# A change to a kernel

A Trainium2 kernel in Tile. Each change is traced through the code before it is run; then its result is given, and at the end why.

## The inputs

From the reference program:

~~~python
kernel_name = 'mk_recurrent_d1_jaxref_r4_cca3bb'
_drawn_inputs = setup_inputs
def setup_inputs(seed: int=0):
    np.random.seed(seed)
    _w = jnp.asarray
    def _L0_attn_setup():
        import jax, jax.numpy as jnp
        import numpy as np
        BATCH, SEQ, D_MODEL, N_HEADS, D_HEAD = (2, 512, 512, 16, 128)
        ATTN_SCALE = np.sqrt(D_HEAD).astype(np.float32)
        IGNORE = jnp.float32(-100000.0)
        key = jax.random.key(seed)
        ks = jax.random.split(key, 5)
        init = 1.0 / np.sqrt(D_MODEL)
        return {'x': jax.random.normal(ks[0], (BATCH, SEQ, D_MODEL), jnp.float32), 'W_Q': jax.random.normal(ks[1], (N_HEADS, D_MODEL, D_HEAD), jnp.float32) * init, 'W_K': jax.random.normal(ks[2], (N_HEADS, D_MODEL, D_HEAD), jnp.float32) * init, 'W_V': jax.random.normal(ks[3], (N_HEADS, D_MODEL, D_HEAD), jnp.float32) * init, 'W_O': jax.random.normal(ks[4], (N_HEADS, D_HEAD, D_MODEL), jnp.float32) * init, 'b_Q': jnp.zeros((N_HEADS, D_HEAD), jnp.float32), 'b_K': jnp.zeros((N_HEADS, D_HEAD), jnp.float32), 'b_V': jnp.zeros((N_HEADS, D_HEAD), jnp.float32), 'b_O': jnp.zeros((D_MODEL,), jnp.float32)}
    _L0_attn_in = _L0_attn_setup()
    def _L0_ffn_setup():
        import jax, jax.numpy as jnp
        import numpy as np
        HIDDEN = 512
        INTER = 1408
        B, S = (2, 512)
        def _ternary(key, shape):
            return jax.random.randint(key, shape, -1, 2).astype(jnp.float32)
        key = jax.random.key(seed)
        ks = jax.random.split(key, 7)
        x = jax.random.normal(ks[0], (B, S, HIDDEN), dtype=jnp.float32)
        gate_w = _ternary(ks[1], (INTER, HIDDEN))
        up_w = _ternary(ks[2], (INTER, HIDDEN))
        down_w = _ternary(ks[3], (HIDDEN, INTER))
        gate_s = jax.random.uniform(ks[4], (INTER,), minval=0.01, maxval=0.1, dtype=jnp.float32)
        up_s = jax.random.uniform(ks[5], (INTER,), minval=0.01, maxval=0.1, dtype=jnp.float32)
        down_s = jax.random.uniform(ks[6], (HIDDEN,), minval=0.01, maxval=0.1, dtype=jnp.float32)
        return {'x': x, 'gate_w': gate_w, 'up_w': up_w, 'down_w': down_w, 'gate_s': gate_s, 'up_s': up_s, 'down_s': down_s}
    _L0_ffn_in = _L0_ffn_setup()
    _d = {'L0_attn_x': _L0_attn_in['x'], 'L0_attn_W_Q': _L0_attn_in['W_Q'], 'L0_attn_W_K': _L0_attn_in['W_K'], 'L0_attn_W_V': _L0_attn_in['W_V'], 'L0_attn_W_O': _L0_attn_in['W_O'], 'L0_attn_b_Q': _L0_attn_in['b_Q'], 'L0_attn_b_K': _L0_attn_in['b_K'], 'L0_attn_b_V': _L0_attn_in['b_V'], 'L0_attn_b_O': _L0_attn_in['b_O'], 'L0_ffn_gate_w': _L0_ffn_in['gate_w'], 'L0_ffn_up_w': _L0_ffn_in['up_w'], 'L0_ffn_down_w': _L0_ffn_in['down_w'], 'L0_ffn_gate_s': _L0_ffn_in['gate_s'], 'L0_ffn_up_s': _L0_ffn_in['up_s'], 'L0_ffn_down_s': _L0_ffn_in['down_s']}
    _x0 = _d['L0_attn_x']
    _d['L0_attn_x'] = jax.random.normal(jax.random.fold_in(jax.random.key(seed), 1), (4, 512, 512), dtype=_x0.dtype)
    del _x0
    return _d
def setup_inputs(seed=0):
    import zlib
    import numpy as np
    out = dict(_drawn_inputs(seed))
    spreads = {'L0_attn_b_Q': (0.0, 0.315),
     'L0_attn_b_K': (0.0, 0.8),
     'L0_attn_b_V': (0.0, 0.1),
     'L0_attn_b_O': (0.0, 0.1)}
    factors = {}
    for name, (base, spread) in spreads.items():
        noise = np.random.default_rng([zlib.crc32(name.encode()), seed]).standard_normal(out[name].shape)
        drawn = base * np.exp(spread * noise) if base else spread * noise
        out[name] = jnp.asarray(drawn.astype(out[name].dtype))
    for name, factor in factors.items():
        out[name] = (out[name] * factor).astype(out[name].dtype)
    return out
~~~

## The kernel

This version passes the check below.

~~~python
import math
from contextlib import ExitStack
import concourse.bass as bass
import concourse.tile as tile
from concourse import mybir
from concourse.bass import ts
from concourse.masks import make_causal_mask, make_identity
from concourse._compat import with_exitstack
F32 = mybir.dt.float32
F32R = mybir.dt.float32r
I32 = mybir.dt.int32
AF = mybir.ActivationFunctionType
ALU = mybir.AluOpType
AX = mybir.AxisListType
PSUM = bass.MemoryType.PSUM
P = 128
HG = 2
IGNORE = -100000.0
EPS = 1e-5
BIG = 3.0e38
WARM = 24
LOW_BITS = (1 << 12) - 1
class Split:
    def __init__(self, hi, lo):
        self.hi, self.lo = hi, lo
    def __getitem__(self, at):
        return Split(self.hi[at], self.lo[at])
    @property
    def hi32(self):
        return self.hi.bitcast(F32)
@with_exitstack
def kernel_body(
    ctx: ExitStack,
    tc: tile.TileContext,
    x: bass.AP,
    w_q: bass.AP,
    w_k: bass.AP,
    w_v: bass.AP,
    w_o: bass.AP,
    consts: bass.AP,
    b_o: bass.AP,
    gate_w: bass.AP,
    up_w: bass.AP,
    down_w: bass.AP,
    down_s: bass.AP,
    out: bass.AP,
):
    nc = tc.nc
    B, S, D = x.shape
    H, E = w_o.shape[0], w_o.shape[1]
    NF = gate_w.shape[0]
    ND = D // P
    NT = S // P
    NG = H // HG
    SCALE = 1.0 / math.sqrt(E)
    const = ctx.enter_context(tc.tile_pool(name="const", bufs=1))
    keep = ctx.enter_context(tc.tile_pool(name="keep", bufs=1))
    dram = ctx.enter_context(tc.tile_pool(name="dram", bufs=1, space=bass.MemoryType.DRAM))
    xnT = [
        Split(
            keep.tile([P, ND, S], F32R, name=f"xh{b}", tag=f"xh{b}"),
            keep.tile([P, ND, S], F32R, name=f"xl{b}", tag=f"xl{b}"),
        )
        for b in range(B)
    ]
    acc_d = [
        [dram.tile([P, D], F32, name=f"acc{b}_{t}", tag=f"acc{b}_{t}") for t in range(NT)]
        for b in range(B)
    ]
    def mm3(ps, a, b, first, last):
        nc.tensor.matmul(ps, a.hi, b.lo, start=first, stop=False)
        nc.tensor.matmul(ps, a.hi, b.hi, start=False, stop=False)
        nc.tensor.matmul(ps, a.lo, b.hi, start=False, stop=last)
    with ExitStack() as at:
        lnp = at.enter_context(tc.tile_pool(name="lnp", bufs=NT))
        small = at.enter_context(tc.tile_pool(name="small", bufs=8))
        rawp = at.enter_context(tc.tile_pool(name="rawp", bufs=4))
        wqkp = at.enter_context(tc.tile_pool(name="wqkp", bufs=2))
        wvop = at.enter_context(tc.tile_pool(name="wvop", bufs=1))
        qkp = at.enter_context(tc.tile_pool(name="qkp", bufs=1))
        vp = at.enter_context(tc.tile_pool(name="vp", bufs=2 * NT))
        pp = at.enter_context(tc.tile_pool(name="pp", bufs=1))
        zp = at.enter_context(tc.tile_pool(name="zp", bufs=HG + 1))
        ap = at.enter_context(tc.tile_pool(name="ap", bufs=4))
        ps_st = at.enter_context(tc.tile_pool(name="ps_st", bufs=3, space=PSUM))
        ps_mm = at.enter_context(tc.tile_pool(name="ps_mm", bufs=5, space=PSUM))
        x_in = {}
        def load_x(b, t):
            xt = lnp.tile([P, D], F32, name="xt", tag="xt")
            nc.sync.dma_start(out=xt, in_=x[b, ts(t, P), :])
            x_in[b, t] = xt
        ident = const.tile([P, P], F32, name="ident")
        mask = const.tile([P, S], F32, name="mask")
        eps = const.tile([P, 1], F32, name="eps")
        def load_const(src, shape, name):
            t = const.tile(shape, F32, name=name)
            nc.gpsimd.dma_start(out=t, in_=src)
            return t
        load_on = [nc.sync]
        def stage(src, name):
            r = rawp.tile([P, D], F32, name=name, tag="raw")
            load_on[0].dma_start(out=r, in_=src)
            return r
        def split_w(dst, raw):
            nc.scalar.copy(dst.hi, raw)
            nc.gpsimd.tensor_tensor(dst.lo, raw, dst.hi32, ALU.subtract)
        def flat(s):
            return Split(s.hi.rearrange("p c e -> p (c e)"), s.lo.rearrange("p c e -> p (c e)"))
        def weight(pool, shape, name, tag):
            return Split(
                pool.tile(shape, F32R, name=name + "h", tag=tag + "h"),
                pool.tile(shape, F32R, name=name + "l", tag=tag + "l"),
            )
        wq, wk, wv, wo = {}, {}, {}, {}
        pending = []
        def split_pending(n):
            for due, dst, raw in [p for p in pending if p[0] <= n]:
                split_w(dst, raw)
            pending[:] = [p for p in pending if p[0] > n]
        def prepare(due, dst, src, name):
            pending.append((due, dst, stage(src, name)))
        def prepare_qk(h, due, due_k=None):
            for d, src, n, when in ((wq, w_q, "wq", due), (wk, w_k, "wk", due_k or due)):
                d[h] = weight(wqkp, [P, ND, E], f"{n}{h}", n)
                prepare(when, flat(d[h]), src[h].rearrange("p c e -> p (c e)"), f"{n}r{h}")
        def prepare_v(g, due):
            wv[g] = weight(wvop, [P, ND, HG * E], f"wv{g}", "wv")
            half = ND // 2
            for i in range(2):
                c = slice(i * half, (i + 1) * half)
                src = w_v[g][:, c, :].rearrange("p c e -> p (c e)")
                prepare(due, flat(wv[g][:, c, :]), src, f"wvr{g}_{i}")
        def prepare_o(g, due):
            wo[g] = weight(wvop, [P, HG, D], f"wo{g}", "wo")
            for i in range(HG):
                prepare(due, wo[g][:, i, :], w_o[g * HG + i], f"wor{g}_{i}")
        xn_of, lo_of = {}, {}
        mv_of, ln_of = {}, {}
        def ln_stats(b, tt):
            mv = small.tile([P, len(tt), 2], F32, name="mv")
            for k, t in enumerate(tt):
                st = small.tile([P, 6], F32, name="st")
                nc.vector.bn_stats(out=st, in_=x_in[b, t])
                nc.vector.bn_aggr(out=mv[:, k, :], in_=st)
            mv_of[b, tuple(tt)] = mv
        def ln_sd(b, tt):
            mv = mv_of.pop((b, tuple(tt)))
            sd = small.tile([P, len(tt)], F32, name="sd")
            nc.scalar.activation(sd, mv[:, :, 1], AF.Sqrt, bias=eps)
            for k, t in enumerate(tt):
                ln_of[b, t] = mv[:, k, :], sd[:, k : k + 1]
        def table(func):
            nc.scalar.activation(small.tile([P, 1], F32, name="junk"), eps, func)
        def warm_up():
            junk = ps_st.tile([P, NT, P], F32, name="warm", tag="st")
            for k in range(WARM):
                nc.tensor.transpose(junk[:, k % NT, :], ident, ident)
        def ln_normalize(b, t):
            xt = x_in.pop((b, t))
            mv, sd = ln_of.pop((b, t))
            rstd = small.tile([P, 1], F32, name="rstd")
            nc.vector.reciprocal(rstd, sd)
            xn = lnp.tile([P, D], F32, name="xn")
            nc.vector.tensor_scalar(xn, xt, mv[:, 0:1], rstd, ALU.subtract, ALU.mult)
            xn_of[b, t] = xn
        def ln_transpose(b, t):
            xn = xn_of.pop((b, t))
            pool, tag = ((ps_st, "st"), (ps_mm, "mm"))[t % 2]
            tr = pool.tile([P, ND, P], F32, name="tr", tag=tag)
            for c in range(ND):
                nc.tensor.transpose(tr[:, c, :], xn[:, ts(c, P)], ident)
            to = xnT[b][:, :, ts(t, P)]
            nc.scalar.copy(to.hi, tr)
            lo_of[b, t] = lambda: nc.vector.tensor_tensor(to.lo, tr, to.hi32, ALU.subtract)
        def ln_low(b, t):
            lo_of.pop((b, t))()
        v_of = {}
        def project_v(g, b, t):
            ps = ps_mm.tile([P, HG * E], F32, name="psv", tag="mm")
            for c in range(ND):
                mm3(ps, xnT[b][:, c, ts(t, P)], wv[g][:, c, :], c == 0, c == ND - 1)
            v = weight(vp, [P, HG * E], f"v{g}_{b}_{t}", "v")
            nc.scalar.copy(v.hi, ps)
            nc.vector.tensor_tensor(v.lo, ps, v.hi32, ALU.subtract)
            v_of.setdefault((g, b), []).append(v)
        def project(b, h, w, bias, name, parts=1):
            ps = ps_mm.tile([P, S], F32, name="ps" + name, tag="mm")
            both = qkp.tile([P, 2, S], F32R, name=name, tag=name)
            q = Split(both[:, 0, :], both[:, 1, :])
            q.both = both
            for k in range(parts):
                at_ = ts(k, S // parts)
                for c in range(ND):
                    mm3(ps[:, at_], w[:, c, :], xnT[b][:, c, at_], c == 0, c == ND - 1)
                yield
                nc.scalar.activation(
                    q.hi[:, at_], ps[:, at_], AF.Identity, bias=bias[:, h : h + 1]
                )
                nc.vector.scalar_tensor_tensor(
                    q.lo[:, at_], ps[:, at_], bias[:, h : h + 1], q.hi32[:, at_],
                    ALU.add, ALU.subtract,
                )
            yield q
        PACK = ((3,), (2,), (1, 0))
        Q = 32
        NQ = P // Q
        NS = NT * (NT + 1) // 2
        row = [t * (t + 1) // 2 * P for t in range(NT)]
        slot = [j * NT - j * (j - 1) // 2 for j in range(NT)]
        def softmax(qT, kT):
            p = pp.tile([P, NS * P], F32, name="p", tag="p")
            of = [p[:, row[t] : row[t] + (t + 1) * P] for t in range(NT)]
            nmax = {}
            for pack in PACK:
                sc = ps_st.tile([P, S], F32, name="sc", tag="st")
                at_ = 0
                where = {}
                for t in pack:
                    n = (t + 1) * P
                    where[t] = sc[:, at_ : at_ + n]
                    if t > 0:
                        mm3(where[t], qT[:, ts(t, P)], kT[:, :n], True, True)
                    at_ += n
                if 0 in pack:
                    two = sc[:, at_ - P : at_ + P]
                    nc.tensor.matmul(two, qT.hi[:, :P], kT.both[:, :, :P], start=True, stop=False)
                    nc.tensor.matmul(where[0], qT.lo[:, :P], kT.hi[:, :P], start=False, stop=True)
                for t in pack:
                    n = (t + 1) * P
                    add = mask[:, S - n :]
                    if t == 0:
                        add = small.tile([P, P], F32, name="add", bufs=1)
                        nc.vector.tensor_tensor(add, two[:, P:], mask[:, S - P :], ALU.add)
                    nmax[t] = small.tile([P, 1], F32, name="nmax", bufs=8)
                    nc.vector.tensor_tensor_reduce(
                        out=of[t],
                        in0=where[t],
                        in1=add,
                        scale=-SCALE,
                        scalar=BIG,
                        op0=ALU.add,
                        op1=ALU.min,
                        accum_out=nmax[t],
                    )
            for pack in PACK:
                for t in pack:
                    tot = small.tile([P, 1], F32, name="tot", bufs=8)
                    rtot = small.tile([P, 1], F32, name="rtot", bufs=8)
                    nc.scalar.activation(
                        of[t], of[t], AF.Exp, bias=nmax[t], scale=-1.0, accum_out=tot
                    )
                    nc.vector.reciprocal(rtot, tot)
                    nc.gpsimd.tensor_scalar(of[t], of[t], rtot, 1.0, ALU.mult, ALU.mult)
            return of
        def turn_p(of):
            sq = pp.tile([P, NQ, NS, Q], F32, name="sq", tag="sq")
            for pack in PACK:
                for t in pack:
                    for j in range(0, t + 1, 2):
                        n = min(2, t + 1 - j)
                        s0 = slot[j] + t - j
                        step = slot[j + 1] + t - j - 1 - s0 if n > 1 else 1
                        src = of[t][:, j * P : (j + n) * P]
                        dst = sq[:, :, s0 : s0 + (n - 1) * step + 1 : step, :]
                        nc.vector.transpose(
                            dst.rearrange("p a s i -> p s a i"),
                            src.rearrange("p (s a i) -> p s a i", s=n, i=Q),
                        )
            by_query = dram.tile([NQ, Q, NQ, NS * Q], F32, name="turn", tag="turn", bufs=2)
            nc.sync.dma_start(
                out=by_query.rearrange("b j a s -> (b j) (a s)"),
                in_=sq.rearrange("p a s i -> p (a s i)"),
            )
            raw = pp.tile([P, NQ, NS * Q], F32, name="ptr", tag="ptr", bufs=2)
            for a in range(NQ):
                nc.sync.dma_start(
                    out=raw[ts(a, Q)], in_=by_query[:, :, a, :].rearrange("b j s -> j b s")
                )
            return raw
        def split_p(raw):
            pt = weight(pp, [P, NS, P], "pt", "pt")
            half = NQ // 2
            for k in range(0, NQ, half):
                src = raw[:, k : k + half].rearrange("p b (s i) -> p b s i", i=Q)
                def dst(part):
                    return part[:, :, k * Q : (k + half) * Q].rearrange(
                        "p s (b i) -> p b s i", i=Q
                    )
                nc.scalar.copy(dst(pt.hi), src)
                nc.vector.tensor_tensor(dst(pt.lo), src, dst(pt.hi32), ALU.subtract)
            return pt
        def transpose_p(of):
            pt = weight(pp, [P, NS, P], "pt", "pt")
            pairs = [(j, t) for j in range(NT) for t in range(j, NT)]
            for s0 in range(0, NS, NT):
                n = min(NT, NS - s0)
                tr = ps_st.tile([P, n, P], F32, name="trp", tag="st")
                for k in range(n):
                    j, t = pairs[s0 + k]
                    nc.tensor.transpose(tr[:, k, :], of[t][:, ts(j, P)], ident)
                to = pt[:, s0 : s0 + n, :]
                nc.scalar.copy(to.hi, tr)
                nc.vector.tensor_tensor(to.lo, tr, to.hi32, ALU.subtract)
            return pt
        def attend(h, pt, vs):
            z = ps_mm.tile([P, NT, P], F32, name="z", tag="mm")
            for j in range(NT):
                c = slice(slot[j], slot[j] + NT - j)
                mm3(z[:, j:, :], vs[j][:, ts(h % HG, E)], pt[:, c, :], j == 0, j == NT - 1)
            zT = weight(zp, [P, NT, P], f"z{h}", "z")
            bias = bv_sb[:, h : h + 1]
            nc.scalar.activation(zT.hi, z, AF.Identity, bias=bias)
            nc.vector.scalar_tensor_tensor(zT.lo, z, bias, zT.hi32, ALU.add, ALU.subtract)
            return zT
        acc_in = {}
        def load_acc(g, b, t, a=None):
            if g > 0:
                if a is None:
                    a = ap.tile([P, D], F32, name="a", tag="a")
                nc.scalar.dma_start(out=a, in_=acc_d[b][t])
                acc_in[b, t] = a
        def project_out(g, b, t, zTs):
            ps = ps_mm.tile([P, D], F32, name="pso", tag="mm")
            for i in range(HG):
                mm3(ps, zTs[i][:, t, :], wo[g][:, i, :], i == 0, i == HG - 1)
            if g == 0:
                a = ap.tile([P, D], F32, name="a", tag="a")
                nc.vector.tensor_tensor(a, ps, bo_bc, ALU.add)
            else:
                a = acc_in.pop((b, t))
                nc.vector.tensor_tensor(a, ps, a, ALU.add)
            nc.sync.dma_start(out=acc_d[b][t], in_=a)
        def small_const():
            t = const.tile([P, 3 * H + 2 * NF], F32, name="consts")
            nc.scalar.dma_start(out=t, in_=consts)
            parts, at_ = [], 0
            for n in (H, H, H, NF, NF):
                parts.append(t[:, at_ : at_ + n])
                at_ += n
            return parts
        n_ffn = 3 * NF
        bits = const.tile([P, D], I32, name="bits")
        looks, looking = list(range(n_ffn)), []
        def load_look():
            if looks:
                k = looks.pop(0)
                src = (gate_w, up_w, down_w)[k % 3][k // 3]
                if k % 3 < 2:
                    src = src.rearrange("p c i -> p (c i)")
                raw = lnp.tile([P, D], F32, name=f"look{k}", tag="xt")
                nc.scalar.dma_start(out=raw, in_=src)
                looking.append(raw)
        def look():
            if looking:
                raw = looking.pop(0)
                nc.vector.tensor_tensor(bits, bits, raw.bitcast(I32), ALU.bitwise_or)
        def low_bits():
            nc.vector.tensor_single_scalar(bits, bits, LOW_BITS, ALU.bitwise_and)
            low = const.tile([P, 1], F32, name="low")
            nc.vector.tensor_reduce(low, bits, AX.X, ALU.max)
            return low
        def any_of(low):
            tot = ps_mm.tile([1, 1], F32, name="lows", tag="mm")
            nc.tensor.matmul(tot, low, ones, start=True, stop=True)
            got = const.tile([1, 1], I32, name="inexact")
            nc.vector.tensor_copy(got, tot)
            return got
        with tc.manual_schedule():
            nc.gpsimd.memset(eps, EPS)
            for t in range(NT):
                load_x(0, t)
            prepare_qk(0, -4, -3)
            prepare_v(0, -2)
            bq_sb, bk_sb, bv_sb, gs_sb, us_sb = small_const()
            table(AF.Sqrt)
            make_identity(nc, ident)
            warm_up()
            nc.gpsimd.memset(bits, 0)
            ones = const.tile([P, 1], F32, name="ones")
            nc.gpsimd.memset(ones, 1.0)
            nc.gpsimd.memset(mask, 0.0)
            make_causal_mask(nc, mask[:, S - P :], mask_val=IGNORE / SCALE)
            ln_stats(0, [0])
            ln_sd(0, [0])
            ln_stats(0, [1])
            ln_sd(0, [1])
            ln_normalize(0, 0)
            split_pending(-4)
            ln_transpose(0, 0)
            ln_stats(0, [2])
            ln_sd(0, [2])
            ln_normalize(0, 1)
            ln_low(0, 0)
            split_pending(-3)
            ln_transpose(0, 1)
            ln_low(0, 1)
            q_of = project(0, 0, wq[0], bq_sb, "q", 2)
            k_of = project(0, 0, wk[0], bk_sb, "k", 2)
            next(q_of)
            split_pending(-2)
            prepare_qk(1, -1)
            ln_stats(0, [3])
            ln_sd(0, [3])
            ln_normalize(0, 2)
            ln_transpose(0, 2)
            ln_normalize(0, 3)
            ln_low(0, 2)
            ln_transpose(0, 3)
            next(k_of)
            ln_low(0, 3)
            next(q_of)
            next(k_of)
            split_pending(-1)
            table(AF.Exp)
            qT = next(q_of)
            kT = next(k_of)
            for t in range(NT):
                load_x(1, t)
            bo_bc = load_const(b_o.broadcast_to([P, D]), [P, D], "bo_bc")
            ds_bc = load_const(down_s.broadcast_to([P, D]), [P, D], "ds_bc")
            project_v(0, 0, 0)
            load_on[0] = nc.scalar
            heads = [(g, b, i) for g in range(NG) for b in range(B) for i in range(HG)]
            zs = {}
            inexact, before, raw = None, None, None
            def attend_last(before, pt):
                g, b, i = before
                zs.setdefault((g, b), []).append(attend(g * HG + i, pt, v_of[g, b]))
            for n, (g, b, i) in enumerate(heads):
                h = g * HG + i
                nxt = heads[n + 1] if n + 1 < len(heads) else None
                gb = g * B + b
                prev = divmod(gb - 1, B) if gb > 0 else None
                ln_next = g == 0 and i == 0 and b + 1 < B
                ln_b = None
                if g == 0 and (b, i) == (0, 0):
                    ln_b = 1
                if g == 0 and i == HG - 1 and b + 2 < B:
                    ln_b = b + 2
                def fill(ks):
                    for t in ks:
                        if i == 0 and not (n == 0 and t == 0):
                            project_v(g, b, t)
                        if i == HG - 1 and prev is not None:
                            project_out(*prev, t, zs[prev])
                if n == 1:
                    pt = split_p(raw)
                of = softmax(qT, kT)
                split_pending(n)
                look()
                half = NT // 2 if nxt is not None else NT - 1
                fill(range(0, half))
                if prev is not None:
                    cut = NT // 2 if n + HG < len(heads) else NT - 1
                    for t in range(cut) if i == 0 else range(cut, NT):
                        load_acc(*prev, t)
                if nxt is None:
                    for k, tag in enumerate(("wvh", "wvl")):
                        two = wvop.tile([P, 2, D], F32, name=f"a_last{k}", tag=tag)
                        for t in range(2):
                            load_acc(g, b, 2 * k + t, two[:, t, :])
                per_g = B * HG
                if (b, i) == (0, HG - 1):
                    prepare_o(g, n + 1)
                if g + 1 < NG:
                    if (b, i) == (1, HG - 1):
                        prepare_qk((g + 1) * HG, (g + 1) * per_g - 2)
                    if (b, i) == (2, HG - 1):
                        prepare_v(g + 1, (g + 1) * per_g - 1)
                    if (b, i) == (B - 1, 0):
                        prepare_qk((g + 1) * HG + 1, (g + 1) * per_g - 1)
                if g > 0:
                    load_look()
                if nxt is not None:
                    raw_next = turn_p(of)
                if n > 1:
                    pt = split_p(raw)
                if nxt is not None:
                    if ln_b is not None and n != 1:
                        ln_stats(ln_b, range(NT))
                    nh = nxt[0] * HG + nxt[2]
                    *_, qT = project(nxt[1], nh, wq[nh], bq_sb, "q")
                    if n == 0:
                        ln_sd(ln_b, range(NT))
                        table(AF.Exp)
                    if ln_next:
                        for t in range(NT):
                            ln_normalize(b + 1, t)
                if nxt is not None:
                    *_, kT = project(nxt[1], nh, wk[nh], bk_sb, "k")
                    raw = raw_next
                if before is not None:
                    attend_last(before, pt)
                if n == 1:
                    ln_stats(ln_b, range(NT))
                if ln_b is not None and n > 0:
                    ln_sd(ln_b, range(NT))
                    table(AF.Exp)
                if ln_next:
                    fill(range(half, NT))
                    for t in range(NT):
                        ln_transpose(b + 1, t)
                        ln_low(b + 1, t)
                    if b + 2 < B:
                        for t in range(NT):
                            load_x(b + 2, t)
                if nxt is None:
                    pt = transpose_p(of)
                if not ln_next:
                    fill(range(half, NT))
                before = g, b, i
                if n == len(heads) - 4:
                    assert not looks and not looking
                    low = low_bits()
                if n == len(heads) - 3:
                    inexact = any_of(low)
            last = (NG - 1, B - 1)
            zs[last].append(attend(H - 1, pt, v_of[last]))
            for t in range(NT):
                project_out(*last, t, zs[last])
    def ffn(exact):
        with ExitStack() as ff:
            fraw = None if exact else ff.enter_context(tc.tile_pool(name="fraw", bufs=2))
            fw = ff.enter_context(tc.tile_pool(name="fw", bufs=6 if exact else 2))
            wdp = ff.enter_context(tc.tile_pool(name="wdp", bufs=1))
            hp = ff.enter_context(tc.tile_pool(name="hp", bufs=NF + 1))
            fp = ff.enter_context(tc.tile_pool(name="fp", bufs=2))
            fa = ff.enter_context(tc.tile_pool(name="fa", bufs=NT if exact else 2))
            ps_g = ff.enter_context(tc.tile_pool(name="ps_g", bufs=2, space=PSUM))
            ps_d = ff.enter_context(tc.tile_pool(name="ps_d", bufs=2, space=PSUM))
            def fsplit(pool, shape, name, tag):
                return Split(
                    pool.tile(shape, F32R, name=name + "h", tag=tag + "h"),
                    pool.tile(shape, F32R, name=name + "l", tag=tag + "l"),
                )
            def fweight(pool, src, name, tag):
                hi = pool.tile([P, D], F32R, name=name + "h", tag=tag + "h")
                if exact:
                    nc.gpsimd.dma_start(out=hi, in_=src)
                    return Split(hi, None)
                lo = pool.tile([P, D], F32R, name=name + "l", tag=tag + "l")
                raw = fraw.tile([P, D], F32, name="r" + name, tag="fraw")
                nc.sync.dma_start(out=raw, in_=src)
                nc.scalar.copy(hi, raw)
                nc.vector.tensor_tensor(lo, raw, hi.bitcast(F32), ALU.subtract)
                return Split(hi, lo)
            def mm(ps, acts, w, weights_stay, first, last):
                pairs = [(acts.lo, w.hi), (acts.hi, w.hi)]
                if not exact:
                    pairs.append((acts.hi, w.lo))
                for k, (a, b) in enumerate(pairs):
                    l, r = (b, a) if weights_stay else (a, b)
                    nc.tensor.matmul(
                        ps, l, r, start=first and k == 0, stop=last and k == len(pairs) - 1
                    )
            wd, hid = {}, {}
            def gate_up(b, f):
                ps = {}
                ws = {}
                for n, src in (("g", gate_w), ("u", up_w)):
                    ws[n] = fweight(fw, src[f].rearrange("p c i -> p (c i)"), f"w{n}{f}", "w" + n)
                if b == 0 and f >= NF // 2:
                    for k in range(2 * (f - NF // 2), min(NF, 2 * (f - NF // 2 + 1))):
                        wd[k] = fweight(wdp, down_w[k], f"wd{k}", f"wd{k}")
                for n in "gu":
                    ps[n] = ps_g.tile([P, S], F32, name="p" + n, tag="p" + n)
                    w = Split(ws[n].hi.rearrange("p (c i) -> p c i", i=P),
                              None if exact else ws[n].lo.rearrange("p (c i) -> p c i", i=P))
                    for c in range(ND):
                        mm(ps[n], xnT[b][:, c, :],
                           Split(w.hi[:, c, :], None if exact else w.lo[:, c, :]),
                           True, c == 0, c == ND - 1)
                sg = fp.tile([P, S], F32, name="sg")
                nc.scalar.activation(sg, ps["g"], AF.Silu, scale=gs_sb[:, f : f + 1])
                hd = fp.tile([P, S], F32, name="hd")
                nc.vector.scalar_tensor_tensor(
                    hd, ps["u"], us_sb[:, f : f + 1], sg, ALU.mult, ALU.mult
                )
                s = fsplit(hp, [P, S], f"h{f}", "h")
                nc.scalar.copy(s.hi, hd)
                nc.vector.tensor_tensor(s.lo, hd, s.hi32, ALU.subtract)
                hid.setdefault(b, []).append(s)
            tail_in = {}
            def load_tail(b, tt):
                for t in tt:
                    a = fa.tile([P, D], F32, name="fa")
                    nc.sync.dma_start(out=a, in_=acc_d[b][t])
                    xt = fa.tile([P, D], F32, name="fx")
                    nc.sync.dma_start(out=xt, in_=x[b, ts(t, P), :])
                    tail_in[b, t] = a, xt
            def down(b, t, parts=1):
                if not exact:
                    load_tail(b, [t])
                a, xt = tail_in.pop((b, t))
                o = fp.tile([P, D], F32, name="o")
                for k in range(parts):
                    c = ts(k, D // parts)
                    pd = ps_d.tile([P, D // parts], F32, name="pd")
                    for f in range(NF):
                        w = Split(wd[f].hi[:, c], None if exact else wd[f].lo[:, c])
                        mm(pd, hid[b][f][:, ts(t, P)], w, False, f == 0, f == NF - 1)
                    nc.vector.tensor_tensor(o[:, c], pd, ds_bc[:, c], ALU.mult)
                    nc.scalar.activation(o[:, c], o[:, c], AF.Silu)
                    nc.vector.tensor_tensor(o[:, c], o[:, c], a[:, c], ALU.mult)
                    nc.vector.tensor_tensor(o[:, c], o[:, c], xt[:, c], ALU.add)
                    nc.sync.dma_start(out=out[b, ts(t, P), c], in_=o[:, c])
            with tc.manual_schedule():
                for b in range(B):
                    for f in range(NF):
                        gate_up(b, f)
                        if f == 0 and b > 0:
                            for t in range(NT):
                                down(b - 1, t)
                    if exact:
                        load_tail(b, range(NT))
                for t in range(NT):
                    down(B - 1, t, 2 if t == NT - 1 else 1)
    flag = nc.values_load(inexact, min_val=0, max_val=P * LOW_BITS)
    with tc.If(flag == 0) as cond:
        ffn(True)
    with cond.Else():
        ffn(False)
def kernel(**inputs):
    import numpy as np
    import concourse.bacc as bacc
    from concourse.bass_utils import run_bass_kernel_spmd
    a = {k: np.asarray(v) for k, v in inputs.items()}
    x = a["L0_attn_x"]
    H, D, E = a["L0_attn_W_Q"].shape
    F = a["L0_ffn_gate_w"].shape[0]
    ND, NF = D // P, F // P
    def by_head(w):
        return w.reshape(H, ND, P, E).transpose(0, 2, 1, 3)
    def by_chunk(w):
        return w.reshape(NF, P, ND, P).transpose(0, 3, 2, 1)
    laid = {
        "x": x,
        "w_q": by_head(a["L0_attn_W_Q"]),
        "w_k": by_head(a["L0_attn_W_K"]),
        "w_v": a["L0_attn_W_V"]
        .reshape(H // HG, HG, ND, P, E)
        .transpose(0, 3, 2, 1, 4)
        .reshape(H // HG, P, ND, HG * E),
        "w_o": a["L0_attn_W_O"],
        "consts": np.concatenate(
            [
                a["L0_attn_b_Q"].T,
                a["L0_attn_b_K"].T,
                a["L0_attn_b_V"].T,
                a["L0_ffn_gate_s"].reshape(NF, P).T,
                a["L0_ffn_up_s"].reshape(NF, P).T,
            ],
            axis=1,
        ),
        "b_o": a["L0_attn_b_O"].reshape(1, D),
        "gate_w": by_chunk(a["L0_ffn_gate_w"]),
        "up_w": by_chunk(a["L0_ffn_up_w"]),
        "down_w": a["L0_ffn_down_w"].T.reshape(NF, P, D),
        "down_s": a["L0_ffn_down_s"].reshape(1, D),
    }
    nc = bacc.Bacc("TRN2", target_bir_lowering=False, num_devices=1)
    arrays, args = {}, []
    for name, v in laid.items():
        v = np.ascontiguousarray(v)
        arrays[f"in_{name}"] = v
        args.append(
            nc.dram_tensor(f"in_{name}", v.shape, mybir.dt.from_np(v.dtype), kind="ExternalInput").ap()
        )
    args.append(nc.dram_tensor("out_0", x.shape, F32, kind="ExternalOutput").ap())
    with tile.TileContext(nc) as tc:
        kernel_body(tc, *args)
    r = run_bass_kernel_spmd(nc, [arrays], core_ids=[0])
    return r.results[0]["out_0"]
~~~

## The check

Each version is built for the chip and then run in the instruction-level simulator with its race detector on. The run must end, and the outputs must be finite and agree with the reference within bounds. A version can fail by a data race, a semaphore race, a deadlock, NaN or inf, wrong values, a read of memory that it has not written, or a refusal by the build. The simulator fills memory that was never written with NaN and refuses most reads of bytes that still belong to an earlier tile. Tile gives a tile its slot at its first write; tiles of one tag take their slots in the order in which the code first writes them, while other ready work may be reordered; a deadlock over slots is found when the kernel is built.

## Change 1, to the kernel above

~~~diff
--- before.py
+++ after.py
@@ -443,13 +443,20 @@
                             project_v(g, b, t)
                         if i == HG - 1 and prev is not None:
                             project_out(*prev, t, zs[prev])
+                early = n < HG * HG or nxt is None
                 if n == 1:
                     pt = split_p(raw)
                 of = softmax(qT, kT)
-                split_pending(n)
+                if n > 1 and early:
+                    pt = split_p(raw)
                 look()
                 half = NT // 2 if nxt is not None else NT - 1
                 fill(range(0, half))
+                if nxt is not None:
+                    raw_next = turn_p(of)
+                if not early:
+                    pt = split_p(raw)
+                split_pending(n)
                 if prev is not None:
                     cut = NT // 2 if n + HG < len(heads) else NT - 1
                     for t in range(cut) if i == 0 else range(cut, NT):
@@ -471,10 +478,6 @@
                         prepare_qk((g + 1) * HG + 1, (g + 1) * per_g - 1)
                 if g > 0:
                     load_look()
-                if nxt is not None:
-                    raw_next = turn_p(of)
-                if n > 1:
-                    pt = split_p(raw)
                 if nxt is not None:
                     if ln_b is not None and n != 1:
                         ln_stats(ln_b, range(NT))
~~~

### Trace

1. The hunks.
 - Hunk 1a adds `early = n < HG * HG or nxt is None`.
 - Hunk 1b moves `split_pending(n)` from after `softmax` to after `fill(range(0, half))`. It touches the raw slots (4) and tags wq/wk (2 each) and wv/wo (1 each).
 - Hunk 1c runs `split_p(raw)` right after `softmax` when `n > 1 and early`, and after `turn_p` when not early. It touches tags ptr (2) and pt (1).
 - Hunk 1d moves `turn_p(of)` ahead of the accumulator loads and prepares. It touches tags p, sq (1 each), turn and ptr (2 each).
 - Hunk 2 deletes the old `turn_p` and `split_p` calls.

2. Constants: B=4, HG=2, H=16, NG=8, so there are 64 heads and `per_g`=8. `early` holds for n=0..3 and n=63.

3. Is `split_p` called exactly once per head, on the right raw?
 - n=0: no call; `before` is None, so `pt` is not read.
 - n=1: the call stands before `softmax`; `n > 1` blocks a second one, and `not early` is false.
 - n=2,3: one call after `softmax`.
 - n=4..62: one call after `turn_p`.
 - n=63: the early call, with raw from n=62.
 `raw = raw_next` still runs later, after `kT`, so each call reads the raw of head n-1. `attend_last(before, pt)` uses that same head. Closed.

4. Can slots of pt and ptr cycle? pt of head n-1 is first written in trip n. The earlier pt, of head n-2, is last read by `attend_last` in trip n-1, which precedes it in both placements. ptr of head n takes the slot of head n-2, whose reader `split_p` ran in trip n-1. At n=2 early, `split_p` reads raw 1, then `turn_p` writes raw 2 over raw 0, read at n=1. At n=63 `transpose_p` takes pt after `attend_last` has read the previous one. Every wait points back in code order.

5. p and sq: `softmax` in trip n overwrites p after the transposes of trip n-1. In trip n, `turn_p` still follows the gpsimd `tensor_scalar(of[t], ...)` in `softmax`. The sq transposes wait for the store DMA of trip n-1. The reload from `by_query` reads what the first DMA wrote; both go through Tile tiles, whose dependencies Tile tracks. The Trainium skill warns that one queue does not order two DMAs, so that tracking is what orders them; the diff does not alter it.

6. Does `fill` now read a weight not yet split?
 - `project_v` for g+1 starts at n=8(g+1); wv is due at 8g+7, one trip earlier.
 - `project_out` for (g,0) runs at n=8g+3; wo is due at 8g+2.
 - `project` reads wq/wk after `split_pending` in the trip: head 8(g+1), projected at 8g+7, has its weight due at 8g+6. The odd head of g+1 is due at 8g+7 and used at 8g+8.
 No consumer in the first `fill` needs a weight due in its own trip.

7. Does a later split overwrite a live weight? wo[g-1] is last read at n=8g+1 and wo[g] is written at 8g+2. wv[g] is last read at 8g+6 and rewritten at 8g+7. wq[2g] is last read at 8g+5 and replaced at 8g+6. wq[2g+1] is last read at 8g+6 and replaced at 8g+7. Moving later inside a trip only widens these gaps.

8. Raw slots: at 8g+3 two qk raws are staged, at 8g+5 two wv raws, four in all. At 8g+6 `split_pending` frees two before `prepare_qk` stages two more, because the split still precedes the prepare lines. All are gone at 8g+7. The wo raws live from 8g+1 to 8g+2. The limit of 4 holds.

9. Queues: scalar issues `load_acc`, stages and looks after the moved calls. A slot `a` waits for a sync store that may now stand behind the `turn_p` DMAs. Those wait for vector transposes, which wait for `softmax`; all are earlier in code, so no circle forms. `look()` still precedes `load_look()`, keeping one raw in flight.

10. Legality: no new operand, shape, pool or engine appears. `split_p` reads SBUF on scalar and vector into SBUF; no PSUM bank is added. `early` is bound before use in each trip, and `raw_next` is bound wherever it is read. Numerics are unchanged.

11. Forecast: nothing found. The riskiest access is the early `split_p` write to the single pt slot at n=2,3,63; it is closed by `attend_last(before, pt)` in the previous trip. The remaining doubt is the engines' build order under slots, where each wait points back. A pass is expected.

Verdict before the run: it passes the check (chance of passing: 95 in 100).

### Result

The version passed the check.

## Why change 1 passed

A near version deadlocked:

~~~text
DeadlockException: Deadlock detected!
Tile wqr3_1604 (needed by I-1605, InstDMACopy from kernel.py::102) is waiting for a slot of tag 'raw' of pool 'rawp' (bufs=4); all of that tag's slots are held by wkr2_1035, wqr2_1031, wvr1_0_1430, wvr1_1_1432.
If the tiles on a line above must be live at the same time, raise bufs= for their tag or give some of them another tag.
  line 673, in kernel: with tile.TileContext(nc) as tc:
~~~

From that version to this one:

~~~diff
--- before.py
+++ after.py
@@ -453,4 +453,9 @@
                 half = NT // 2 if nxt is not None else NT - 1
                 fill(range(0, half))
+                if nxt is not None:
+                    raw_next = turn_p(of)
+                if not early:
+                    pt = split_p(raw)
+                split_pending(n)
                 if prev is not None:
                     cut = NT // 2 if n + HG < len(heads) else NT - 1
@@ -474,9 +479,4 @@
                 if g > 0:
                     load_look()
-                if nxt is not None:
-                    raw_next = turn_p(of)
-                if not early:
-                    pt = split_p(raw)
-                split_pending(n)
                 if nxt is not None:
                     if ln_b is not None and n != 1:
~~~

The easiest place to break is the `raw` tag, `bufs=4`, at n=6 (g=0, b=3, i=0). At n=3 `prepare_qk` stages wqr2 and wkr2 with due 6; at n=5 `prepare_v` stages wvr1_0 and wvr1_1 with due 7. All four slots are then full, and at n=6 `prepare_qk((g + 1) * HG + 1, ...)` stages wqr3.

What keeps this right is `split_pending(n)` standing after `fill(range(0, half))` and before the prepare lines: with n=6 its `split_w` calls read wqr2 and wkr2, so two slots come free first.

The near version called `split_pending(n)` after the prepares and `load_look()`. There wqr3's load needs a slot, while the copies that would release wkr2 and wqr2 stand later in the code. The message lists exactly those four holders and names the waiting `InstDMACopy` of wqr3. The rule (in an order fixed by `tc.manual_schedule()`, a load waits for a slot whose release needs a later instruction on the same engine, here scalar) comes from the message and the code; the near build found it, so no program existed.

The original order, with `split_pending(n)` right after `softmax`, kept the same guard. The two moves that share the hunk, `turn_p` and `split_p`, hold no slot of tag `raw`; the kernel above makes both calls after `load_look()`, with `split_pending(n)` before the prepares, and it passes.

On a chip. No chip run of this version is shown, and a pass in the simulator leaves that open.

The trace in hindsight. The forecast was right. Step 8 decided it: raws staged at 8g+3 and 8g+5 make four, and the split at 8g+6 frees two "before `prepare_qk` stages two more". For g=0 these are trips 3, 5 and 6, which agree with the four holders in the message. One clause is loose: step 9 says that a sync store "may now stand behind the `turn_p` DMAs", but in code order the `project_out` stores and the `turn_p` DMAs follow one another on sync just as they did before the change; its conclusion holds. Step 11 ranked the early `split_p` write to pt as the riskiest access, whereas the run places the narrow margin in the `raw` slots that step 8 had already closed. The pass settles for the build and simulator the doubts of step 9 about queues and slots and of step 4 about pt and ptr.

To carry over. When a call that releases staging buffers is moved within a loop trip, count the live tiles of that tag at the trip where new ones are staged, and check that the release still precedes the staging in the code.
